# A change to a kernel

A Trainium2 kernel in Tile for eight cores. Each change is traced through the code before it is run; then its result is given, and at the end why.

## The inputs

From the reference program:

~~~python
kernel_name = 'mk_adaln_ffn_d1_seqx_r4_71960d'
~~~

The reference program's inputs, by name, type and shape, before any split over the cores:

~~~text
x: bfloat16 [64, 64, 1024]
cond_128: bfloat16 [64, 128]
fside_S_0: bfloat16 [64]
L0_cond_weight: bfloat16 [64, 16, 9]
L0_cond_c_weight: bfloat16 [64, 128]
L0_ffn_W: bfloat16 [1024, 1024]
L0_ffn_b: bfloat16 [1024]
L0_ffn_A: bfloat16 [8, 1024, 16]
L0_ffn_B: bfloat16 [8, 16, 1024]
L0_ffn_p_scores: bfloat16 [8]
~~~

## The kernel

This version passes the check below.

~~~python
from concourse import mybir
from concourse.libnrt import (
    PhysicalAddress,
    get_dma_mask_from_physical,
    logical_to_physical_core_id,
)
F32 = mybir.dt.float32
BF16 = mybir.dt.bfloat16
ACT = mybir.ActivationFunctionType
ALU = mybir.AluOpType
P = 128
NB = 8
NT = 4
NP = 8
D = 1024
GV = (0, 1)
PIECES = ((0, 512), (512, 1024))
def input_shard_spec():
    return {
        "x": (("core_a", "core_b", "hbm"), None, None),
        "cond_128": (("core_a", "core_b", "hbm"), None),
    }
def kernel(tc, ins, outs):
    nc = tc.nc
    x, cond = ins["x"], ins["cond_128"]
    bias, cw, ccw = ins["fside_S_0"], ins["L0_cond_weight"], ins["L0_cond_c_weight"]
    W, bf, A, Bm, ps = (ins["L0_ffn_" + k] for k in ("W", "b", "A", "B", "p_scores"))
    x, cond, bias, cw, ccw, W, bf, A, Bm, ps = (
        h[tuple(slice(None) for _ in h.shape)] for h in (x, cond, bias, cw, ccw, W, bf, A, Bm, ps)
    )
    out_rows = outs[0][:, :, :].rearrange("n c l -> (n c) l").rearrange("(r t p) j -> t p r j", r=8, t=NT)
    with (
        tc.tile_pool(name="const", bufs=1) as cp,
        tc.tile_pool(name="work", bufs=2) as wp,
        tc.psum_pool(name="psb", bufs=1) as pb,
        tc.psum_pool(name="pss", bufs=2) as psm,
        tc.manual_schedule(),
    ):
        recv = [cp.tile([P, 7, D], BF16, name=f"recv{t}") for t in range(NT)]
        K = [[pb.tile([P, 512], F32, name=f"K{i}{j}", tag=f"K{i}{j}") for j in range(2)] for i in range(3)]
        w_nat = cp.tile([64, 16, 9], BF16, name="w_nat")
        nc.sync.dma_start(out=w_nat[:], in_=cw)
        cond_sb = cp.tile([NB, 128], BF16, name="cond_sb")
        nc.scalar.dma_start(out=cond_sb[:], in_=cond)
        ccw_sb = cp.tile([64, 128], BF16, name="ccw_sb")
        nc.scalar.dma_start(out=ccw_sb[:], in_=ccw)
        warm = cp.tile([P, 512], BF16, name="warm")
        nc.vector.memset(warm[:], 0.0)
        act_warm = cp.tile([1, 8], F32, name="act_warm")
        nc.vector.memset(act_warm[:], 1.0)
        nc.scalar.activation(act_warm[:], act_warm[:], ACT.Sqrt)
        ident = cp.tile([P, P], BF16, name="ident")
        nc.gpsimd.memset(ident[:], 0.0)
        mask = cp.tile([64, 2, 4], BF16, name="mask")
        nc.gpsimd.memset(mask[:], 1.0)
        nc.gpsimd.affine_select(
            out=ident[:], in_=ident[:], compare_op=ALU.not_equal, fill=1.0,
            base=0, pattern=[[-1, P]], channel_multiplier=1,
        )
        nc.gpsimd.affine_select(
            out=mask[:], in_=mask[:], compare_op=ALU.is_ge, fill=0.0,
            base=0, pattern=[[0, 2], [-16, 4]], channel_multiplier=1,
        )
        nc.gpsimd.affine_select(
            out=mask[:], in_=mask[:], compare_op=ALU.is_ge, fill=0.0,
            base=15, pattern=[[0, 2], [16, 4]], channel_multiplier=-1,
        )
        bias_sb = cp.tile([1, 64], BF16, name="bias_sb")
        nc.gpsimd.dma_start(out=bias_sb[:], in_=bias.unsqueeze(0))
        ps_sb = cp.tile([P, 1], BF16, name="ps_sb")
        nc.gpsimd.dma_start(out=ps_sb[:], in_=ps.unsqueeze(1).to_broadcast([8, 16]).unsqueeze(2))
        x_pad = [cp.tile([P, D + 8], BF16, name=f"x{t}") for t in range(NT)]
        for t in range(NT):
            nc.gpsimd.memset(x_pad[t][:, 0:4], 0.0)
            nc.gpsimd.memset(x_pad[t][:, D + 4 : D + 8], 0.0)
        ones = cp.tile([P, P], BF16, name="ones")
        nc.gpsimd.memset(ones[:], 1.0)
        with tc.collective(
            replica_groups=[list(range(8))], shared_outs=[r[:] for r in recv], sems=len(PIECES) * NT
        ) as cc:
            def load_x(t):
                nc.sync.dma_start(
                    out=x_pad[t][:, 4 : D + 4],
                    in_=x[2 * t : 2 * t + 2].rearrange("n c l -> (n c) l"),
                )
            wd, wn = {}, {}
            def load_w(g):
                j0 = 256 * g
                if g in GV:
                    wd[g] = cp.tile([P, 8, 256], BF16, name=f"wd{g}")
                    for q in range(4):
                        nc.sync.dma_start(
                            out=wd[g][32 * q : 32 * q + 32],
                            in_=W[j0 : j0 + 256, 256 * q : 256 * q + 256].rearrange(
                                "(m i) l -> i m l", i=32
                            ),
                        )
                else:
                    wn[g] = cp.tile([P, 2, D], BF16, name=f"wn{g}")
                    for k in range(2):
                        nc.sync.dma_start(
                            out=wn[g][:, k], in_=W[j0 + k * P : j0 + (k + 1) * P, :]
                        )
            load_x(0)
            load_w(0)
            load_w(3)
            load_w(1)
            load_x(1)
            a_nat = cp.tile([P, 8, NP * 16], BF16, name="a_nat")
            nc.sync.dma_start(out=a_nat[:], in_=A.rearrange("e (b p) r -> b e (p r)", p=NP))
            load_w(2)
            b_sb = cp.tile([P, D], BF16, name="b_sb")
            nc.sync.dma_start(out=b_sb[:], in_=Bm.rearrange("e r o -> (e r) o"))
            bf_bc = cp.tile([P, D], BF16, name="bf_bc")
            nc.sync.dma_start(out=bf_bc[:], in_=bf.unsqueeze(0).to_broadcast([P, D]))
            load_x(2)
            load_x(3)
            def dummy(n):
                for _ in range(n):
                    nc.tensor.matmul(K[0][0][:], lhsT=warm[:, 0:P], rhs=warm[:], start=True, stop=True)
            dummy(6)
            cT = cp.tile([P, 72], BF16, name="cT")
            condb = cp.tile([P, NB, P], BF16, name="condb")
            c_ps = psm.tile([P, 72], BF16, name="c_ps", tag="sm")
            nc.tensor.transpose(c_ps[:, 0:8], cond_sb[:], ident[0:8, 0:8])
            nc.tensor.transpose(c_ps[:, 8:72], ccw_sb[:], ident[0:64, 0:64])
            nc.scalar.copy(out=cT[:], in_=c_ps[:])
            nc.gpsimd.tensor_copy(out=condb[:], in_=cT[:, 0:8].unsqueeze(2).to_broadcast([P, NB, P]))
            E = cp.tile([64, 9, 8, 16], BF16, name="E")
            v_ps = psm.tile([P, 9, 64], BF16, name="v_ps", tag="sm")
            V = cp.tile([P, 9, 64], BF16, name="V")
            for k0 in range(0, 9, 3):
                nc.vector.tensor_tensor(
                    out=E[:, k0 : k0 + 3],
                    in0=w_nat[:, :, k0 : k0 + 3].rearrange("o c k -> o k c").unsqueeze(2).to_broadcast([64, 3, 8, 16]),
                    in1=mask[:].rearrange("o a g -> o (a g)").unsqueeze(1).unsqueeze(3).to_broadcast([64, 3, 8, 16]),
                    op=ALU.mult,
                )
            for r in range(9):
                nc.tensor.transpose(
                    v_ps[:, 8 - r, :], E[:, r].rearrange("o n c -> o (n c)"), ident[0:64, 0:64]
                )
            nc.vector.tensor_copy(out=V[:], in_=v_ps[:])
            ps_f = cp.tile([P, 1], F32, name="ps_f")
            ctxb = cp.tile([P, NB, 64], F32, name="ctxb")
            def ctx_m():
                ctx_ps = psm.tile([P, NB, 64], F32, name="ctx_ps", tag="sm")
                for n in range(NB):
                    nc.tensor.matmul(
                        ctx_ps[:, n], lhsT=condb[:, n], rhs=cT[:, 8:72], start=n == 0, stop=False,
                        skip_group_check=True,
                    )
                nc.tensor.matmul(
                    ctx_ps[:], lhsT=ones[0:1, :], rhs=bias_sb[:].unsqueeze(1).to_broadcast([1, NB, 64]),
                    start=False, stop=True, skip_group_check=True,
                )
                nc.scalar.copy(out=ctxb[:], in_=ctx_ps[:])
            yT = [cp.tile([P, NP, P], BF16, name=f"yT{t}") for t in range(NT)]
            order = [7] + [i for i in range(16) if i not in (7, 8)] + [8]
            def conv_mm(t, cps):
                for i, s in enumerate(order):
                    p0, p1 = max(0, s - 8), min(7, s)
                    r0, npz = 8 - s + p0, p1 - p0 + 1
                    for q in range(4):
                        n2, h = q // 2, q % 2
                        rows = slice(32 * q, 32 * q + 32)
                        nc.tensor.matmul(
                            cps[n2][h][:, p0 * 32 : (p1 + 1) * 32],
                            lhsT=x_pad[t][rows, s : s + 8 * 127 + 1 : 8],
                            rhs=V[rows, r0 : r0 + npz, h * 32 : h * 32 + 32],
                            start=i == 0, stop=i == 15, tile_position=(32 * q, 0),
                            skip_group_check=True,
                        )
            def conv_evac(t, cps):
                for q in range(4):
                    n2, h = q // 2, q % 2
                    o = n2 * 64 + h * 32
                    nc.vector.tensor_tensor(
                        out=yT[t][:, :, o : o + 32],
                        in0=cps[n2][h][:, 0:256].rearrange("b (p o) -> b p o", p=NP),
                        in1=ctxb[:, 2 * t + n2, h * 32 : h * 32 + 32].unsqueeze(1).to_broadcast([P, NP, 32]),
                        op=ALU.add,
                    )
            a_sb = cp.tile([P, NP, 8, 16], BF16, name="a_sb")
            wT = [cp.tile([P, NP, 256], BF16, name=f"wT{g}") for g in range(4)]
            def w_dve(g, k):
                nc.vector.transpose(
                    out=wT[g][:, :, k * P : (k + 1) * P].rearrange("b p (m i) -> b m p i", i=32),
                    in_=wd[g][:, 4 * k : 4 * k + 4].rearrange("q m (a p) -> q m p a", p=NP),
                )
            def w_pe(g, k):
                w_ps = psm.tile([P, NP, P], BF16, name="w_ps", tag="sm")
                for p in range(NP):
                    nc.tensor.transpose(w_ps[:, p], wn[g][:, k, p::8], ident[:])
                nc.scalar.copy(out=wT[g][:, :, k * P : (k + 1) * P], in_=w_ps[:])
            def z_mm(t, bank, off, g, c0, cn):
                for p in range(NP):
                    nc.tensor.matmul(
                        bank[:, off : off + cn], lhsT=yT[t][:, p], rhs=wT[g][:, p, c0 : c0 + cn],
                        start=p == 0, stop=p == NP - 1, skip_group_check=True,
                    )
            uT = [None] * NT
            def u_mm(t):
                u_ps = psm.tile([P, P], F32, name="u_ps", tag="sm")
                for p in range(NP):
                    nc.tensor.matmul(
                        u_ps[:], lhsT=a_sb[:, p].rearrange("b e r -> b (e r)"), rhs=yT[t][:, p],
                        start=p == 0, stop=p == NP - 1,
                    )
                uT[t] = wp.tile([P, P], BF16, name="uT")
                nc.scalar.activation(uT[t][:], u_ps[:], ACT.Copy, scale=ps_f[:])
            st = [cp.tile([P, 10], F32, name=f"st{t}") for t in range(NT)]
            def m_mm(t, m_ps):
                for j in range(2):
                    nc.tensor.matmul(
                        m_ps[j][:], lhsT=uT[t][:], rhs=b_sb[:, j * 512 : (j + 1) * 512],
                        start=True, stop=True,
                    )
                return m_ps
            m_sb = {}
            def m_evac(t, m_ps):
                s = st[t]
                m_sb[t] = wp.tile([P, D], F32, name="m_sb")
                for j in range(2):
                    js = slice(j * 512, (j + 1) * 512)
                    nc.scalar.copy(out=m_sb[t][:, js], in_=m_ps[j][:])
                junk = wp.tile([P, D], BF16, name="junk")
                nc.scalar.activation(junk[:], m_sb[t][:], ACT.Square, accum_out=s[:, 0:1])
                nc.scalar.activation(s[:, 1:2], s[:, 0:1], ACT.Sqrt)
                nc.gpsimd.tensor_scalar(
                    out=s[:, 2:3], in0=s[:, 1:2], scalar1=1e-6, scalar2=2.0, op0=ALU.add, op1=ALU.mult,
                )
            zb, zx = {}, {}
            def z_part(t, bank, i, c0, c1, last):
                if t not in zb:
                    zb[t] = wp.tile([P, D], F32, name="zb")
                    zx[t] = wp.tile([P, D], F32, name="zx")
                cs = slice(c0, c1)
                s = st[t]
                nc.vector.tensor_tensor(
                    out=zb[t][:, cs], in0=bank[:, 0 : c1 - c0], in1=bf_bc[:, cs], op=ALU.add
                )
                junk = wp.tile([P, 512], BF16, name="junkz")
                nc.scalar.activation(
                    junk[:, 0 : c1 - c0], zb[t][:, cs], ACT.Square, accum_out=s[:, 4 + i : 5 + i]
                )
                eng = nc.vector if last else nc.gpsimd
                eng.tensor_tensor(
                    out=zx[t][:, cs], in0=zb[t][:, cs], in1=x_pad[t][:, 4 + c0 : 4 + c1], op=ALU.add
                )
            o_sb = [cp.tile([P, D], BF16, name=f"o{t}") for t in range(NT)]
            def fin(t):
                s = st[t]
                nc.gpsimd.tensor_tensor(out=s[:, 7:8], in0=s[:, 4:5], in1=s[:, 5:6], op=ALU.add)
                nc.vector.reciprocal(s[:, 3:4], s[:, 2:3])
                nc.scalar.activation(s[:, 8:9], s[:, 6:7], ACT.Sqrt, bias=s[:, 7:8])
                nc.vector.tensor_scalar(
                    out=s[:, 9:10], in0=s[:, 8:9], scalar1=s[:, 3:4], scalar2=1.0,
                    op0=ALU.mult, op1=ALU.min,
                )
                for j in range(2):
                    js = slice(j * 512, (j + 1) * 512)
                    nc.vector.scalar_tensor_tensor(
                        out=o_sb[t][:, js], in0=m_sb[t][:, js], scalar=s[:, 9:10], in1=zx[t][:, js],
                        op0=ALU.mult, op1=ALU.add,
                    )
                send(tc, cc, t, recv[t], o_sb[t], out_rows[t])
            def small():
                return psm.tile([P, 512], F32, name="zc", tag="sm")
            nc.gpsimd.tensor_copy(out=ps_f[:], in_=ps_sb[:])
            nc.gpsimd.tensor_copy(out=a_sb[:], in_=a_nat[:].rearrange("b e (p r) -> b p e r", p=NP))
            dummy(2)
            conv_mm(0, (K[1], K[2]))
            w_dve(0, 0)
            ctx_m()
            w_pe(3, 0)
            w_pe(3, 1)
            conv_evac(0, (K[1], K[2]))
            w_dve(0, 1)
            w_dve(1, 0)
            zA, zB = K[0]
            z_mm(0, zA, 0, 0, 0, 128)
            z_mm(0, zB, 0, 3, 0, 256)
            z_mm(0, zA, 128, 0, 128, 128)
            conv_mm(1, (K[1], K[2]))
            conv_evac(1, (K[1], K[2]))
            u_mm(0)
            w_pe(2, 0)
            z_mm(0, zA, 256, 1, 0, 128)
            w_dve(1, 1)
            w_pe(2, 1)
            m_mm(0, K[1])
            m_evac(0, K[1])
            z_mm(0, zA, 384, 1, 128, 128)
            z_part(0, zB, 0, 768, 1024, False)
            zC = small()
            z_part(0, zA, 1, 0, 512, False)
            z_mm(0, zC, 0, 2, 0, 256)
            z_part(0, zC, 2, 512, 768, True)
            fin(0)
            u_mm(1)
            m_mm(1, K[1])
            m_evac(1, K[1])
            a, b, c = 2, 0, 1
            for t in range(1, NT):
                (zA, zB), cps = K[a], (K[b], K[c])
                z_mm(t, zA, 0, 0, 0, 256)
                z_mm(t, zA, 256, 1, 0, 256)
                z_part(t, zA, 0, 0, 512, False)
                if t + 1 < NT:
                    conv_mm(t + 1, cps)
                z_mm(t, zB, 0, 2, 0, 256)
                if t + 1 < NT:
                    conv_evac(t + 1, cps)
                z_part(t, zB, 1, 512, 768, False)
                if t + 1 < NT:
                    u_mm(t + 1)
                zC = small()
                z_mm(t, zC, 0, 3, 0, 256)
                z_part(t, zC, 2, 768, 1024, True)
                fin(t)
                if t + 1 < NT:
                    m_mm(t + 1, cps[0])
                    m_evac(t + 1, cps[0])
                a, b, c = c, a, b
def send(tc, cc, t, recv, o_sb, out_rows):
    nc = tc.nc
    for arm in tc.SwitchCoreId([mybir.EngineType.Pool, mybir.EngineType.SP], n=256):
        rank = arm.logical % 8
        base = arm.logical - rank
        node = arm.node_id_4
        root = logical_to_physical_core_id(base, node, trn_type="TRN2")
        if rank == 0:
            inc = 0
            for r in range(1, 8):
                ph = logical_to_physical_core_id(base + r, node, trn_type="TRN2")
                inc += bin(get_dma_mask_from_physical(ph, root)).count("1")
            if t == 0:
                cc.wait_entry_barrier(synchronizes=[recv[:]])
            nc.sync.dma_start(out=out_rows[:, 0, :], in_=o_sb[:])
            for i, (a, b) in enumerate(PIECES):
                cc.wait_inc(cc.sems[len(PIECES) * t + i], inc, acquire=[recv[:, :, a:b]])
                nc.sync.dma_start(out=out_rows[:, 1:8, a:b], in_=recv[:, :, a:b])
        else:
            pa = PhysicalAddress.from_phys(root, node_id=node)
            for i, (a, b) in enumerate(PIECES):
                cc.remote_dma(
                    recv[:, rank - 1, a:b], o_sb[:, a:b], remote_sem=cc.sems[len(PIECES) * t + i],
                    pid=pa.pnc, routing_id=pa.rid,
                    dma_engine_mask=get_dma_mask_from_physical(arm.pa.phys, root),
                )
~~~

## The check

Each version is built for the chip and then run in the instruction-level simulator with its race detector on. The run must end, and the outputs must be finite and agree with the reference within bounds. A version can fail by a data race, a semaphore race, a deadlock, NaN or inf, wrong values, a read of memory that it has not written, or a refusal by the build. The simulator fills memory that was never written with NaN and refuses most reads of bytes that still belong to an earlier tile. Tile gives a tile its slot at its first write; tiles of one tag take their slots in the order in which the code first writes them, while other ready work may be reordered; a deadlock over slots is found when the kernel is built.

## Change 1, to the kernel above

~~~diff
--- before.py
+++ after.py
@@ -88,13 +88,10 @@
                 j0 = 256 * g
                 if g in GV:
                     wd[g] = cp.tile([P, 8, 256], BF16, name=f"wd{g}")
-                    for q in range(4):
-                        nc.sync.dma_start(
-                            out=wd[g][32 * q : 32 * q + 32],
-                            in_=W[j0 : j0 + 256, 256 * q : 256 * q + 256].rearrange(
-                                "(m i) l -> i m l", i=32
-                            ),
-                        )
+                    nc.sync.dma_start(
+                        out=wd[g][:].rearrange("(q i) m l -> q i m l", i=32),
+                        in_=W[j0 : j0 + 256].rearrange("(i m) (q l) -> q i m l", i=32, l=256),
+                    )
                 else:
                     wn[g] = cp.tile([P, 2, D], BF16, name=f"wn{g}")
                     for k in range(2):
@@ -104,13 +101,13 @@
             load_x(0)
             load_w(0)
             load_w(3)
+            a_nat = cp.tile([P, 8, NP * 16], BF16, name="a_nat")
+            nc.sync.dma_start(out=a_nat[:], in_=A.rearrange("e (b p) r -> b e (p r)", p=NP))
+            b_sb = cp.tile([P, D], BF16, name="b_sb")
+            nc.sync.dma_start(out=b_sb[:], in_=Bm.rearrange("e r o -> (e r) o"))
             load_w(1)
             load_x(1)
-            a_nat = cp.tile([P, 8, NP * 16], BF16, name="a_nat")
-            nc.sync.dma_start(out=a_nat[:], in_=A.rearrange("e (b p) r -> b e (p r)", p=NP))
             load_w(2)
-            b_sb = cp.tile([P, D], BF16, name="b_sb")
-            nc.sync.dma_start(out=b_sb[:], in_=Bm.rearrange("e r o -> (e r) o"))
             bf_bc = cp.tile([P, D], BF16, name="bf_bc")
             nc.sync.dma_start(out=bf_bc[:], in_=bf.unsqueeze(0).to_broadcast([P, D]))
             load_x(2)
@@ -121,11 +118,6 @@
             dummy(6)
             cT = cp.tile([P, 72], BF16, name="cT")
             condb = cp.tile([P, NB, P], BF16, name="condb")
-            c_ps = psm.tile([P, 72], BF16, name="c_ps", tag="sm")
-            nc.tensor.transpose(c_ps[:, 0:8], cond_sb[:], ident[0:8, 0:8])
-            nc.tensor.transpose(c_ps[:, 8:72], ccw_sb[:], ident[0:64, 0:64])
-            nc.scalar.copy(out=cT[:], in_=c_ps[:])
-            nc.gpsimd.tensor_copy(out=condb[:], in_=cT[:, 0:8].unsqueeze(2).to_broadcast([P, NB, P]))
             E = cp.tile([64, 9, 8, 16], BF16, name="E")
             v_ps = psm.tile([P, 9, 64], BF16, name="v_ps", tag="sm")
             V = cp.tile([P, 9, 64], BF16, name="V")
@@ -137,10 +129,17 @@
                     op=ALU.mult,
                 )
             for r in range(9):
+                if r == 3:
+                    dummy(1)
                 nc.tensor.transpose(
                     v_ps[:, 8 - r, :], E[:, r].rearrange("o n c -> o (n c)"), ident[0:64, 0:64]
                 )
             nc.vector.tensor_copy(out=V[:], in_=v_ps[:])
+            c_ps = psm.tile([P, 72], BF16, name="c_ps", tag="sm")
+            nc.tensor.transpose(c_ps[:, 0:8], cond_sb[:], ident[0:8, 0:8])
+            nc.tensor.transpose(c_ps[:, 8:72], ccw_sb[:], ident[0:64, 0:64])
+            nc.scalar.copy(out=cT[:], in_=c_ps[:])
+            nc.gpsimd.tensor_copy(out=condb[:], in_=cT[:, 0:8].unsqueeze(2).to_broadcast([P, NB, P]))
             ps_f = cp.tile([P, 1], F32, name="ps_f")
             ctxb = cp.tile([P, NB, 64], F32, name="ctxb")
             def ctx_m():
@@ -184,9 +183,10 @@
             a_sb = cp.tile([P, NP, 8, 16], BF16, name="a_sb")
             wT = [cp.tile([P, NP, 256], BF16, name=f"wT{g}") for g in range(4)]
             def w_dve(g, k):
+                ps = slice(4 * k, 4 * k + 4)
                 nc.vector.transpose(
-                    out=wT[g][:, :, k * P : (k + 1) * P].rearrange("b p (m i) -> b m p i", i=32),
-                    in_=wd[g][:, 4 * k : 4 * k + 4].rearrange("q m (a p) -> q m p a", p=NP),
+                    out=wT[g][:, ps, :].rearrange("b p (i m) -> b m p i", m=8),
+                    in_=wd[g][:].rearrange("q m (a p) -> q m p a", p=NP)[:, :, ps],
                 )
             def w_pe(g, k):
                 w_ps = psm.tile([P, NP, P], BF16, name="w_ps", tag="sm")
@@ -218,12 +218,15 @@
                     )
                 return m_ps
             m_sb = {}
-            def m_evac(t, m_ps):
+            def m_evac(t, m_ps, step=None):
                 s = st[t]
-                m_sb[t] = wp.tile([P, D], F32, name="m_sb")
-                for j in range(2):
-                    js = slice(j * 512, (j + 1) * 512)
-                    nc.scalar.copy(out=m_sb[t][:, js], in_=m_ps[j][:])
+                if step != 1:
+                    m_sb[t] = wp.tile([P, D], F32, name="m_sb")
+                    for j in range(2):
+                        js = slice(j * 512, (j + 1) * 512)
+                        nc.scalar.copy(out=m_sb[t][:, js], in_=m_ps[j][:])
+                if step == 0:
+                    return
                 junk = wp.tile([P, D], BF16, name="junk")
                 nc.scalar.activation(junk[:], m_sb[t][:], ACT.Square, accum_out=s[:, 0:1])
                 nc.scalar.activation(s[:, 1:2], s[:, 0:1], ACT.Sqrt)
@@ -271,40 +274,40 @@
             nc.gpsimd.tensor_copy(out=a_sb[:], in_=a_nat[:].rearrange("b e (p r) -> b p e r", p=NP))
             dummy(2)
             conv_mm(0, (K[1], K[2]))
+            ctx_m()
             w_dve(0, 0)
-            ctx_m()
+            w_dve(0, 1)
             w_pe(3, 0)
             w_pe(3, 1)
             conv_evac(0, (K[1], K[2]))
-            w_dve(0, 1)
+            zA, zB = K[0]
+            z_mm(0, zA, 0, 0, 0, 256)
+            u_mm(0)
+            z_mm(0, zB, 0, 3, 0, 256)
             w_dve(1, 0)
-            zA, zB = K[0]
-            z_mm(0, zA, 0, 0, 0, 128)
-            z_mm(0, zB, 0, 3, 0, 256)
-            z_mm(0, zA, 128, 0, 128, 128)
+            w_dve(1, 1)
+            m_mm(0, K[1])
+            m_evac(0, K[1], 0)
+            w_pe(2, 0)
+            w_pe(2, 1)
+            z_mm(0, zA, 256, 1, 0, 256)
+            m_evac(0, K[1], 1)
             conv_mm(1, (K[1], K[2]))
+            z_part(0, zB, 0, 768, 1024, False)
+            z_part(0, zA, 1, 0, 512, False)
             conv_evac(1, (K[1], K[2]))
-            u_mm(0)
-            w_pe(2, 0)
-            z_mm(0, zA, 256, 1, 0, 128)
-            w_dve(1, 1)
-            w_pe(2, 1)
-            m_mm(0, K[1])
-            m_evac(0, K[1])
-            z_mm(0, zA, 384, 1, 128, 128)
-            z_part(0, zB, 0, 768, 1024, False)
             zC = small()
-            z_part(0, zA, 1, 0, 512, False)
             z_mm(0, zC, 0, 2, 0, 256)
+            u_mm(1)
             z_part(0, zC, 2, 512, 768, True)
             fin(0)
-            u_mm(1)
-            m_mm(1, K[1])
-            m_evac(1, K[1])
             a, b, c = 2, 0, 1
             for t in range(1, NT):
                 (zA, zB), cps = K[a], (K[b], K[c])
                 z_mm(t, zA, 0, 0, 0, 256)
+                if t == 1:
+                    m_mm(1, K[1])
+                    m_evac(1, K[1])
                 z_mm(t, zA, 256, 1, 0, 256)
                 z_part(t, zA, 0, 0, 512, False)
                 if t + 1 < NT:
~~~

### Trace

1. The hunks in order.
   - `load_w`, g in (0, 1): four DMAs of 32 partitions become one. The W row split changes from `(m i)` to `(i m)`. Touches `wd[0]`, `wd[1]`.
   - SP loads: `a_nat` and `b_sb` move ahead of `load_w(1)`.
   - `c_ps`, `cT`, `condb` move behind `v_ps`; tag `sm`, two PSUM slots.
   - `dummy(1)` enters before the transpose with r == 3; bank K[0][0].
   - `w_dve`: k now picks four values of p instead of half the columns; a local `ps` appears.
   - `m_evac` gets `step`: 0 copies, 1 computes the norm, None does both.
   - The t = 0 schedule is reordered, and `m_mm(1)`, `m_evac(1)` move into the t = 1 trip. Touches K0 to K2, `sm`, and tags `uT`, `m_sb`, `junk`.

2. The W load. Destination `"(q i) m l -> q i m l", i=32` has sizes 4, 32, 8, 256. Source `W[j0 : j0 + 256].rearrange("(i m) (q l) -> q i m l", i=32, l=256)` has m = 8, q = 4: the same sizes. Each side covers 262144 elements. Partition 32q+i, slot m, column l receives W[j0 + 8i + m, 256q + l]. First element: partition 0 gets W[j0, 0]. Middle: q = 1, i = 3, m = 2 puts W[j0 + 26, 256 + l] in partition 35. Last: partition 127, m = 7, l = 255 gets W[j0 + 255, 1023]. All 128 partitions are written once.

3. Is the destination legal, given two dims that step partitions? The Trainium skill's DMA page warns that an SBUF-side pattern whose non-leading dim steps whole partitions mis-addresses, and names `(k p) f -> p k f`. Here q steps 32 rows with count 4 and i steps one row with count 32, in the order q, i. That is one run of 128 partitions at step one, so the pair can fold into a single leading dim, unlike the named case. On the source side, i steps 8192 and m steps 1024 with count 8, so i and m fold into 256 rows of step 1024, leaving q, row, l: three dims. The old split, i step 1024 and m step 32768, would not fold in the order i, m. Whether the builder folds the destination, or carries the patterns as four dims, is not printed. This stays the one open risk: a refusal, or wrong bytes if q and i are carried unfolded.

4. Does `w_dve` undo the new layout? Input after the slice is `[q, m, p, a]` = 128, 8, 4, 32, with l = 8a + p. Output `wT[g][:, ps, :].rearrange("b p (i m) -> b m p i", m=8)` is 128, 8, 4, 32. A 32x32 block transposes partition 32q+i, element a into partition 32q+a, element i. So wT[32q+a, p, 8i+m] = wd[32q+i, m, 8a+p] = W[j0+8i+m, 256q+8a+p]. With b = 32q+a the column is 8b+p, the layout that `w_pe` makes from `wn[g][:, k, p::8]`. Test b = 35, p = 2, output column 26: q = 1, a = 3, i = 3, m = 2 gives W[j0+26, 282], and 8·35+2 = 282. The values agree. Both operands are bf16 in SBUF, start in partition 0, and have three free dims as before.

5. Does the local `ps` hide the input `ps`? The name is local to `w_dve`; `ps_sb` is loaded outside it. Nothing is altered there.

6. Since k selects p, any column of wT[g] needs both calls. `w_dve(0, 0)` and `w_dve(0, 1)` stand before `z_mm(0, zA, 0, 0, 0, 256)`. `w_dve(1, 0)` and `w_dve(1, 1)` stand before `z_mm(0, zA, 256, 1, 0, 256)`. `w_pe(3, 0/1)` precede the zB group, `w_pe(2, 0/1)` precede zC. No half-written wT is read.

7. The moved loads only change position on SP. `a_nat` still precedes the GpSimd copy to `a_sb`, which precedes `u_mm(0)`; `b_sb` precedes `m_mm(0, K[1])`. Tile supplies the completion waits.

8. Tag `sm`, in order of first write: v, c, ctx, w30, w31, u0, w20, w21, zC0, u1, u2, zC1, u3, zC2, zC3. ctx takes v's slot after `tensor_copy(out=V[:]...)`, which stands before it; w30 takes c's after the ACT copy to `cT`. u0 takes w30's slot after its ACT copy. zC0 takes w20's slot, u1 takes w21's. Could u1 wait for zC0's reader, which comes later in `z_part(0, zC, 2, ...)`? No: u1 needs w21's slot, whose ACT copy is earlier. u2 needs zC0's, released by z_part in the t = 0 part. Every release precedes its user in code, so no cycle closes.

9. `dummy(1)` writes K[0][0] with start and stop between v_ps transposes. Different bank, and the first real use of K[0] is `z_mm(0, zA, 0, ...)` with start at p == 0. The transposes accumulate nothing.

10. `ctx_m` reads `condb` and `cT`, both written before it in the new order, and precedes `conv_evac(0)`, which reads `ctxb`. Closed.

11. Bank K1 in sequence: conv 0 writes, `conv_evac(0)` reads, `m_mm(0, K[1])` writes, `m_evac(0, K[1], 0)` copies it out, conv 1 writes, `conv_evac(1)` reads, `m_mm(1, K[1])` writes, `m_evac(1)` reads, conv 2 writes through cps = (K[0], K[1]). Each overwrite stands after the read of the old data, and the readers are on other engines, where Tile orders the bank. Each conv's four row tiles write four different banks, and two convs that write one bank are separated by these evacuations, so the row-tile warning on the PSUM page is not met.

12. K0: zA is written at 0:256 by g0 and at 256:512 by g1. The second start clears the bank's bits, not its data, and the first group is finished. `z_part(0, zA, 1, 0, 512)` follows both. In t = 1 `m_mm(1)` falls between two z groups in K2; it writes K1 only. conv 2 writes K0 after z_part 0 has read zA and zB.

13. `m_evac` split: step 0 allocates and fills m_sb[0], then returns; step 1 skips the allocation and writes junk, s[:, 0:1], s[:, 1:2], s[:, 2:3]. `fin(0)` reads s[:, 2:3] later. Entries 4, 5, 6 come from z_part 0, 1, 2, all before `fin(0)`. For t = 1 the default None does both parts before `fin(1)`.

14. Rotating tiles: uT0 and uT1 occupy two slots; uT2 needs uT0's release at `m_mm(0)`, long past. m_sb2 needs m_sb0's last read in `fin(0)`, before it. `u_mm(1)` reads yT[1] after `conv_evac(1)` and writes uT1 before `m_mm(1)`. No collective semaphore or send order changes: fin runs for 0, 1, 2, 3.

15. Weighing. The algebra, slots and banks close. The riskiest new access is the single W DMA; the fold of q and i into 128 consecutive partitions, and of i and m into 256 rows of W, is what supports it, while the builder's handling of four dims is unseen. The forecast is a pass, with a refusal of that DMA as the main alternative.

Verdict before the run: it passes the check (chance of passing: 71 in 100).

### Result

The version read memory that it had not written, or went out of bounds.

~~~text
concourse.bass_interp.WorkerFailure: Worker process crashed during simulation: 1 (exit code 1), 2 (exit code 1), 3 (exit code 1), 4 (exit code 1), 5 (exit code 1), 6 (exit code 1), 7 (exit code 1), 8 (exit code 1)
Worker 1 raised ValueError: wd0_160: access pattern [[65536, 4], [256, 256], [1, 256]] at element offset 0, with 2-byte elements, spans bytes [0, 131072) of each partition, counted from the tensor's first byte there, but the tensor's bytes there are [0, 4096). On trn2 a run past the end does not wrap into the next partition: it lands on whatever is allocated after the tensor in the same one. Keep the access inside the tensor, or allocate one tensor that covers the whole range
(The other workers' errors are in this exception's `raised`, and on stderr.)
~~~

## Trying a fix

The message refuses the destination of the single W load into `wd0`. One partition of `wd[g]` holds 8·256 = 2048 elements, 4096 bytes. `"(q i) m l -> q i m l"` leads with q, step 32·2048 = 65536, count 4. Then i (2048, 32) and m (256, 8) become `[256, 256]`: likely folded together, as i and m also fold in W. Only dim 0 may step partitions, so 256 rows of 256 elements run along one partition: 65536·2 = 131072 bytes against 4096. Step 3 left this open. The line `out=wd[g][:].rearrange(...)` set it off. A repair must keep i alone as the partition dim; q steps differently in W, so one DMA per q does that. The `(i m)` layout stays, since `w_dve` depends on it.

~~~diff
--- before.py
+++ after.py
@@ -89,8 +89,11 @@
                 if g in GV:
                     wd[g] = cp.tile([P, 8, 256], BF16, name=f"wd{g}")
-                    nc.sync.dma_start(
-                        out=wd[g][:].rearrange("(q i) m l -> q i m l", i=32),
-                        in_=W[j0 : j0 + 256].rearrange("(i m) (q l) -> q i m l", i=32, l=256),
-                    )
+                    for q in range(4):
+                        nc.sync.dma_start(
+                            out=wd[g][32 * q : 32 * q + 32],
+                            in_=W[j0 : j0 + 256, 256 * q : 256 * q + 256].rearrange(
+                                "(i m) l -> i m l", i=32
+                            ),
+                        )
                 else:
                     wn[g] = cp.tile([P, 2, D], BF16, name=f"wn{g}")
~~~

Each destination is 32 partitions with 8·256 elements inside each, and the four slices fill all 128 partitions with the bytes that `w_dve` expects. The new risk is that i and m still fold in W and the destination's leading dim with them; the loads of `b_sb` and `w_nat`, contiguous on both sides, pass and argue against it. The reordered schedule's banks and slots close in the trace. Chance of passing: 87 in 100.

The patched version passed the check.

The run confirms that one load per q, with its 32 partitions in dim 0, ends the refusal, and that the `(i m)` layout, `w_dve` and the new schedule agree together; no hunk was tested alone, and nothing ran on a chip. The patch cures the fault and gives up the single W load. "A repair must keep i alone as the partition dim" is too narrow: the rule asks that only dim 0 step partitions.

## Why change 1 failed

The Trainium skill's SBUF and DMA pages give the rule: an SBUF operand's partitions come from dim 0 alone, and later dims run along the partition. Before the change, each slice `wd[g][32 * q : 32 * q + 32]` put 32 consecutive partitions in dim 0, and q lived in the Python loop. A chip would be harmed: the DMA page says such a pattern builds, runs and puts data in unrelated SBUF bytes, measured on trn2.

The trace in hindsight. Step 3 went wrong. It reached the right line and cited the right warning, then set it aside: "so the pair can fold into a single leading dim". It left the builder's folding open, but the forecast leaned on a fold of q and i that the printed pattern shows was not made. In the source, `"(i m) (q l) -> q i m l"`, q steps 256 elements and i steps 8192, while i and m do fold into 256 rows of step 1024, as the step itself noted. The printed destination shows the same grouping. Without a fold of q and i, the written order leaves i in a non-leading dim that steps whole partitions, the very case the step had cited. Step 15 counted both folds as support for a pass, though the printed pattern shows that the first was not made; it did name a refusal of that DMA as the main alternative.

Step 2's "All 128 partitions are written once" is false for the access as built: dim 0 has a count of 4, so it starts in four partitions only. Step 4's algebra needs the load to land as step 2 says. In the patched version it does, with `w_dve` unchanged, and the outputs agree with the reference. Steps 8, 11 and 12, on the slots and banks of the new schedule, also fit the patched version's pass.

To carry over. When several DMAs into partition blocks are merged into one by splitting an SBUF tile's partition dimension, check that only dim 0 of the SBUF-side pattern steps partitions, and do not count on the split pair being folded back.
